# A change to a kernel

A Trainium2 kernel in raw Bass. Each change is traced through the code before it is run; then its result is given, and at the end why.

## The inputs

From the reference program:

~~~python
kernel_name = 'mk_gps_d1_gnn_r8_1d8c5e'
~~~

The reference program's inputs, by name, type and shape:

~~~text
x: float32 [2500, 1024]
src: int32 [42500]
dst: int32 [42500]
edge_weight: float32 [42500]
L0_gnn_W: float32 [1024, 1024]
L0_mix_Wq: float32 [1024, 1024]
L0_mix_bq: float32 [1024]
L0_mix_Wk: float32 [1024, 1024]
L0_mix_bk: float32 [1024]
L0_mix_Wv: float32 [1024, 1024]
L0_mix_bv: float32 [1024]
L0_mix_weights: float32 [16, 64, 64]
L0_ffn_w_gate: float32 [512, 1024]
L0_ffn_w_up: float32 [512, 1024]
L0_ffn_w_down: float32 [1024, 512]
~~~

## The kernel

This version passes the check below. Parts that the changes do not touch are left out, as marked.

~~~python
import numpy as np
import concourse.bass as bass
from concourse import mybir
F32 = mybir.dt.float32
F32R = mybir.dt.float32r
BF16 = mybir.dt.bfloat16
I32 = mybir.dt.int32
U32 = mybir.dt.uint32
ALU = mybir.AluOpType
ACT = mybir.ActivationFunctionType
AX = mybir.AxisListType
P = 128
NODES = 2500
EDGES = 42500
D = 1024
KT = D // P
INNER = 512
HEADS = 16
HD = D // HEADS
ROWS = 125
TILES = NODES // ROWS
GT = 4
GN = GT * ROWS
GROUPS = TILES // GT
LN_EPS = 1e-5
QUANT_EPS = 1e-5
ROUND = 1.5 * 2.0 ** 23
A_PITCH = 2560
CH_BLOCK = 8
PAIRS = CH_BLOCK // 2
FULL = EDGES // P
TAIL = EDGES - FULL * P
AHEAD = 2
PER_IT = 4
ITERS = 2 * GROUPS
BLOCKS = AHEAD + PER_IT * ITERS
CHUNKS = BLOCKS * CH_BLOCK
ROWS_C = CHUNKS + 2 * CH_BLOCK
assert CHUNKS * P >= EDGES
CT = ROWS_C // 4
SBUF_AT = 16640
SMALL_AT = SBUF_AT
KEYS_AT = SMALL_AT + 4096
W_AT = KEYS_AT + 5 * 4 * ROWS_C
S_AT = W_AT + 2 * 4 * KT * D
E_AT = S_AT + 4 * TILES * D
END_AT = 229368
def split_rows(eng, dst, src, sem):
    cut = 112
    eng.dma_start(dst[0:cut], src[0:cut]).then_inc(sem, 16)
    eng.dma_start(dst[cut:ROWS], src[cut:ROWS]).then_inc(sem, 16)
def layer_kernel(nc, x, src, dst, edge_weight, W, Wq, bq, Wk, bk, Wv, bv, mix_w, w_gate, w_up, w_down, out):
    A = nc.dram_tensor("A_dense", (A_PITCH, A_PITCH), F32).ap()
    key_d = nc.dram_tensor("key_rows", (ROWS_C, P), F32).ap()
    ew_d = nc.dram_tensor("weight_rows", (ROWS_C, P), F32).ap()
    xnT_d = nc.dram_tensor("xnT", (TILES, P, KT, ROWS), F32).ap()
    uT_d = nc.dram_tensor("uT", (2, P, KT, NODES), F32).ap()
    z_d = nc.dram_tensor("z", (NODES, D), F32).ap()
    r_d = nc.dram_tensor("r", (NODES, D), F32).ap()
    wT_d = nc.dram_tensor("ternary", (12, P, D), BF16).ap()
    cursor = {}
    def zone(label, at, end):
        cursor[label] = at
        def put(name, shape, dt=F32):
            size = 2 if dt == BF16 else 4
            here = cursor[label]
            cursor[label] = here + (int(np.prod(shape[1:])) * size + 31) // 32 * 32
            assert cursor[label] <= end, (name, cursor[label], end)
            return nc.alloc_sbuf_tensor_at(name, shape, dt, offset=here)
        return put
# ... lines 71 to 106 left out
    WH = wz("WH", [P, KT, D], F32R)
    WL = wz("WL", [P, KT, D], F32R)
    w1 = zone("W1", W_AT, S_AT)
    XT = w1("XT", [P, GT, KT, ROWS])
    iedge = w1("iedge", [P, 2, ROWS_C], I32)
    kT_sb = w1("kT_sb", [P, 8, P])
    X = zone("S1", S_AT, E_AT)("X", [P, TILES, D])
# ... lines 114 to 117 left out
    S = zone("S3", S_AT, E_AT)("S", [P, TILES, D])
# ... lines 119 to 126 left out
    XN = zone("E1a", at, END_AT)("XN", [P, 2, D])
# ... lines 128 to 151 left out
    SH = w3("SH", [P, 2, D], F32R)
    SL = w3("SL", [P, 2, D], F32R)
# ... lines 154 to 158 left out
    AH = [e3(f"AH{i}", [P, GN], F32R) for i in range(2)]
    AL = [e3(f"AL{i}", [P, GN], F32R) for i in range(2)]
# ... lines 161 to 168 left out
    PS = nc.alloc_psum_tensor("PS", [P, 8, 512], F32)
    PS16 = PS[:, :, :].bitcast(BF16)
    def two_banks(slot):
        return PS[:, 2 * slot:2 * slot + 2, :].rearrange("p b n -> p (b n)")
    def by_block(ap):
        return ap.rearrange("p (k n) -> p k n", k=KT)
    def sem(name):
        return nc.alloc_semaphore(name)
    def sems(name, n=2):
        return [sem(f"{name}{i}") for i in range(n)]
    HALF = TILES // 2
    Q_BLOCKS = ITERS * KT // 2
    ZX_END = 32 * (HALF + 1)
    s_Ar = sems("s_Ar", 2)
    s_Azero = sems("s_Azero", 2)
    s_acc = sems("s_acc", GT)
# ... lines 185 to 190 left out
    s_const = sem("s_const")
    s_edges = sem("s_edges")
    s_ew = sem("s_ew")
# ... lines 194 to 223 left out
    s_pair = sems("s_pair", 2)
# ... lines 225 to 228 left out
    s_r = sems("s_r", GT)
    s_rmv = sem("s_rmv")
    s_rout = sem("s_rout")
    s_row = sems("s_row", 2)
# ... lines 233 to 248 left out
    s_u = sems("s_u", 2)
    s_uev = sems("s_uev", 2)
    s_uout = sems("s_uout", 2)
# ... lines 252 to 269 left out
    s_xth = sems("s_xth", 2)
    s_xtl = sems("s_xtl", 2)
    s_xtr = sems("s_xtr", 2)
    s_z = sems("s_z", 2)
    s_zin = sem("s_zin")
    s_zx = sems("s_zx", 2)
    def product3(o, lh, ll, rh, rl, start, stop):
        nc.tensor.matmul(o, lh, rl, start=start, stop=False)
        nc.tensor.matmul(o, ll, rh, start=False, stop=False)
        return nc.tensor.matmul(o, lh, rh, start=False, stop=stop)
    def edge_pair(dve, pair, uses, block_slot, i):
        slot = i % 2
        row, wrow = (b[:, block_slot, 2 * i * P:(2 * i + 2) * P] for b in (keyrow, ewrow))
        dve.wait_ge(s_pair[slot], uses)
        for c in range(2):
            col = bass.ds(pair * 2 + c, 1)
            nc.vector.scalar_tensor_tensor(junk[:, slot, 2 * c:2 * c + 2, :].rearrange("p a n -> p (a n)"), row,
                                           key[:, col], wrow, ALU.is_equal, ALU.mult, accum_out=wtot[:, col])
        nc.vector.scalar_tensor_tensor(junk[:, slot, 4, :], row[:, 0:P], key[:, bass.ds(pair * 2, 1)],
                                       earlier[:, 1, :], ALU.is_equal, ALU.mult,
                                       accum_out=dup[:, bass.ds(pair * 2, 1)])
        nc.vector.scalar_tensor_tensor(junk[:, slot, 5:7, :].rearrange("p a n -> p (a n)"), row,
                                       key[:, bass.ds(pair * 2 + 1, 1)],
                                       earlier[:, :, :].rearrange("p a n -> p (a n)"), ALU.is_equal, ALU.mult,
                                       accum_out=dup[:, bass.ds(pair * 2 + 1, 1)]).then_inc(s_pair[slot], 1)
    def edge_flags(dve, b):
        for k in range(2):
            dve.wait_ge(s_pair[k], (b + 1) * (PAIRS // 2))
        cols = bass.ds(b * CH_BLOCK, CH_BLOCK)
        nc.vector.tensor_scalar(dup[:, cols], dup[:, cols], 1.0, None, ALU.min).then_inc(s_flags, 1)
    def wait_stage4(eng):
        for i in range(2):
            eng.wait_ge(s_zx[i], 32 * (HALF + 1))
            eng.wait_ge(s_xt[i], 16 * (TILES + 1))
            eng.wait_ge(s_xth[i], TILES + 1 - i)
            eng.wait_ge(s_xtl[i], TILES + 1 - i)
            eng.wait_ge(s_mm[i], TILES)
            eng.wait_ge(s_xout[i], 32 * HALF)
            eng.wait_ge(s_fout[i], 16 * 6)
# ... lines 309 to 315 left out
    def load_key_rows(eng, b, slot):
        for buf, dram in ((keyrow, key_d), (ewrow, ew_d)):
            eng.dma_start(buf[:, slot, :], dram[bass.ds(b * CH_BLOCK, CH_BLOCK), :].rearrange("(o c) p -> o (c p)", o=1)
                         .to_broadcast([P, CH_BLOCK * P])).then_inc(s_row[slot], 16)
    def load_row_block(eng, w, j):
        eng.dma_start(wst[:, j % 2, :], w[j * P:(j + 1) * P, :]).then_inc(s_wst[j % 2], 16)
# ... lines 322 to 324 left out
    def _(sp):
# ... lines 326 to 346 left out
        def load_group(g):
            sp.dma_start(xg[:, :, :, :].rearrange("p t k r -> p t (k r)"),
                         xnT_d[bass.ds(g * GT, GT)].rearrange("t p k r -> p t (k r)")).then_inc(s_xg, 16)
# ... lines 350 to 365 left out
        for b in range(AHEAD):
            for k in range(2):
                sp.wait_ge(s_pair[k], (b + 1) * (PAIRS // 2))
            load_key_rows(sp, b + AHEAD, b)
        def stage2_group(mat, g):
            it = g + mat * GROUPS
            for j in range(KT):
                if j:
                    out_u(mat, it, g, j - 1)
                elif isinstance(g, int) and g == 0:
                    if mat:
                        out_u(mat - 1, it - 1, GROUPS - 1, KT - 1)
                else:
                    out_u(mat, it - 1, g - 1, KT - 1)
                if j == 4:
                    for hl in (s_xgh, s_xgl):
                        sp.wait_ge(hl, it * GT + 2 * GT)
                    load_group((g + 2) % GROUPS)
                if j % 2:
                    b = it * PER_IT + AHEAD + j // 2
                    for k in range(2):
                        sp.wait_ge(s_pair[k], (b + 1) * (PAIRS // 2))
                    load_key_rows(sp, b + AHEAD, (j // 2) % 2)
        def out_u(mat, it, g, j):
            sp.wait_ge(s_uev[j % 2], it * (KT // 2) + j // 2 + 1)
            sp.dma_start(uT_d[mat, :, j, bass.ds(g * GN, GN)], usb[:, j % 2, :]).then_inc(s_uout[j % 2], 16)
        def load_tile(t, i):
            sp.dma_start(xt[:, i].rearrange("p k r -> p (k r)"),
                         xnT_d[bass.ds(t, 1)].rearrange("o p k r -> (o p) (k r)")).then_inc(s_xt[i], 16)
        def load_units(u, slot):
            for m in range(2):
                sp.dma_start(uu[:, slot, :, m, :], uT_d[m, :, bass.ds((u % GT) * 2, 2), bass.ds((u // GT) % GROUPS * GN, GN)]
                             ).then_inc(s_ut[slot], 16)
        for mat in range(2):
            stage2_group(mat, 0)
            with sp.Fori(1, GROUPS) as g:
                stage2_group(mat, g)
        out_u(1, ITERS - 1, GROUPS - 1, KT - 1)
        for i in range(2):
            sp.wait_ge(s_uout[i], Q_BLOCKS * 16)
            sp.wait_ge(s_u[i], Q_BLOCKS)
            sp.wait_ge(s_sq[i], Q_BLOCKS)
            sp.wait_ge(s_row[i], 32 * (BLOCKS // 2 + 1))
            sp.wait_ge(s_pair[i], BLOCKS * PAIRS // 2)
            sp.wait_ge(s_Azero[i], 8 * A_PITCH // P)
        load_tile(0, 0)
        def load_rows_of(w, n, j):
            rows, arrived, _ = row_blocks[n + j]
            sp.dma_start(rows, w[j * P:(j + 1) * P, :]).then_inc(arrived, 16)
        for k in range(2, 5):
            load_rows_of(W, 0, k)
        load_tile(1, 1)
# ... lines 418 to 450 left out
        def load_x(t, i):
            split_rows(sp, zx[:, i, :], x[bass.ds(t * ROWS, ROWS), :], s_zx[i])
        def load_rows(n):
            f, a = divmod(n % 12, 4)
            if f < 2:
                rows = (w_gate, w_up)[f][a * P:(a + 1) * P, :]
                sp.dma_start(fwb[:, n % 2, :], rows).then_inc(s_fw[n % 2], 16)
            else:
                rows = w_down[2 * a * P:2 * (a + 1) * P, :].rearrange("(b p) n -> p b n", p=P)
                sp.dma_start(fwb[:, n % 2, :].rearrange("p (b n) -> p b n", b=2), rows).then_inc(s_fw[n % 2], 16)
# ... lines 461 to 463 left out
        def stage4_tile(h, i, chunk):
            t = h * 2 + i
            nxt = (t + 2) % TILES
            sp.wait_ge(s_xth[i], h + HALF + 1)
            sp.wait_ge(s_xtl[i], h + HALF + 1)
            load_tile(nxt, i)
            if chunk is None and isinstance(h, int) and t < 6:
                for a in range(2):
                    sp.wait_ge(s_fabs, 2 * t + a + 1)
                    load_rows(2 * t + a + 2)
            if chunk is not None:
                if chunk + 2 < 12:
                    sp.wait_ge(s_fq16[i], chunk // 2 + 1)
                    load_rows(12 + chunk + 2)
                sp.wait_ge(s_fT[i], chunk // 2 + 1)
                sp.dma_start(wT_d[chunk], fTb[:, i, :]).then_inc(s_fout[i], 16)
            sp.wait_ge(s_z[i], h + 1)
            split_rows(sp, z_d[bass.ds(t * ROWS, ROWS), :], zx[:, i, :], s_xout[i])
            sp.wait_ge(s_xout[i], h * 32 + 32)
            load_x(nxt, i)
# ... lines 484 to 489 left out
        def load_A(s, g, i):
            sp.dma_start(Araw[:, i, :], A[bass.ds(s * ROWS, P), bass.ds(g * GN, GN)]).then_inc(s_Ar[i], 16)
# ... lines 492 to 501 left out
        def load_next_A(hh):
            for i in range(2):
                sp.wait_ge(s_hi5[i], hh + 1)
                sp.wait_ge(s_lo5[i], hh + 1)
                load_A(((hh + 1) % HALF) * 2 + i, (hh + 1) // HALF, i)
# ... lines 507 to 516 left out
        def load_r(t, i):
            split_rows(sp, rt[:, i, :], r_d[bass.ds(t * ROWS, ROWS), :], s_zx[i])
# ... lines 519 to 584 left out
        def load_z(g):
            split_rows(pool, zr[:, :, :], z_d[bass.ds(g * GN, GN), :].rearrange("(t r) d -> r t d", r=ROWS), s_zin)
        def store_r(g):
            split_rows(pool, r_d[bass.ds(g * GN, GN), :].rearrange("(t r) d -> r t d", r=ROWS), zr[:, :, :], s_rout)
# ... lines 589 to 605 left out
    def _(act):
# ... lines 607 to 626 left out
        def high_of_group_tile(n_group, t):
            nc.scalar.activation(xgH[:, bass.ds(n_group % 2, 1), :, t * ROWS:(t + 1) * ROWS]
                                 .rearrange("p o k r -> p (o k) r"), xg[:, t], ACT.Copy).then_inc(s_xgh, 1)
# ... lines 630 to 636 left out
        def high_of_rows(mat, j):
            act.wait_ge(s_wtr[j % 2], mat * (KT // 2) + j // 2 + 1)
            nc.scalar.activation(WH[:, :, j * P:(j + 1) * P], by_block(two_banks(j % 2)), ACT.Copy).then_inc(s_wh[j % 2], 1)
            load_row_block(act, (Wq, Wk, W)[mat + (j + 2) // KT], (j + 2) % KT)
        def evacuate_u(it, j):
            m = it * (KT // 2) + j // 2
            act.wait_ge(s_u[j % 2], m + 1)
            act.wait_ge(s_uout[j % 2], m * 16)
            nc.scalar.activation(usb[:, j % 2, :], PS[:, 6 + j % 2, 0:GN], ACT.Copy).then_inc(s_uev[j % 2], 1)
        def stage2_group(mat, g, own=False, ahead=False):
            it = g + mat * GROUPS
            if own:
                for j in range(2):
                    high_of_rows(mat, j)
            for j in range(KT):
                m = it * (KT // 2) + j // 2
                act.wait_ge(s_q[j % 2], m + 1)
                act.wait_ge(s_u[j % 2], m)
                bias = bqk[:, mat, j:j + 1]
                nc.scalar.activation(qH[:, j % 2, :], PS[:, 4 + j % 2, 0:GN], ACT.Identity, bias=bias)
                nc.scalar.activation(squares[:, j % 2, :], PS[:, 4 + j % 2, 0:GN], ACT.Square, bias=bias,
                                     accum_out=ssq[:, bass.ds(it * KT + j, 1)]).then_inc(s_sq[j % 2], 1)
                if own and j + 2 < KT:
                    high_of_rows(mat, j + 2)
                if ahead:
                    high_of_rows(mat + 1, j)
                if j:
                    evacuate_u(it, j - 1)
                elif not own:
                    evacuate_u(it - 1, KT - 1)
                if j == 0:
                    act.wait_ge(s_xg, it * 16 + 32)
                if j < GT:
                    high_of_group_tile(it + 1, j)
# ... lines 671 to 676 left out
            stage2_group(1, g)
        evacuate_u(ITERS - 1, KT - 1)
        def high_of_tile(i, m):
            act.wait_ge(s_xt[i], m * 16 + 16)
            act.wait_ge(s_mm[i], m)
            nc.scalar.activation(xtH[i][:, :, :], xt[:, i], ACT.Copy).then_inc(s_xth[i], 1)
        for k in range(KT):
            rows, arrived, count = row_blocks[k]
            act.wait_ge(arrived, count)
            nc.scalar.activation(WH[:, k, :], rows, ACT.Copy).then_inc(s_w2h, 1)
            if k == 0:
                high_of_tile(0, 0)
        act.wait_ge(s_norm, 2)
# ... lines 690 to 727 left out
        def high_of_sources(s, i, m):
            act.wait_ge(s_Ar[i], m * 16 + 16)
            act.wait_ge(s_pe5[i], m)
            nc.scalar.activation(AH[i][0:ROWS, :], Araw[0:ROWS, i, :], ACT.Copy)
            nc.scalar.activation(SH[0:ROWS, i, :], S[0:ROWS, bass.ds(s, 1), :].rearrange("p o n -> p (o n)"),
                                 ACT.Copy).then_inc(s_hi5[i], 1)
        def high_of_pair(g, h):
            for i in range(2):
                high_of_sources(h * 2 + i, i, g * HALF + h)
        def deviation(g):
            act.wait_ge(s_rmv, g + 1)
            nc.scalar.activation(std[0:ROWS, 0:GT], group_mv[0:ROWS, :, 1], ACT.Sqrt, bias=eps[0:ROWS, :]).then_inc(s_std, 1)
        def integers(g, d):
            act.wait_ge(s_rq[d % 2], g * (GT // 2) + d // 2 + 1)
            nc.scalar.activation(rq16[0:ROWS, bass.ds(g * GT + d, 1), :].rearrange("p o n -> p (o n)"),
                                 rc[0:ROWS, d % 2, :], ACT.Identity, bias=neg_round[0:ROWS, :]).then_inc(s_rq16[d % 2], 1)
        for i in range(2):
            act.wait_ge(s_mm[i], TILES)
        with act.Fori(0, HALF) as h:
            high_of_pair(0, h)
        with act.Fori(1, GROUPS) as g:
            high_of_pair(g, 0)
            deviation(g - 1)
            high_of_pair(g, 1)
            for d in range(GT):
                high_of_pair(g, 2 + d)
                integers(g - 1, d)
            with act.Fori(2 + GT, HALF) as h:
                high_of_pair(g, h)
        deviation(GROUPS - 1)
        def transposed_x(i, m):
            act.wait_ge(s_rtr[i], m + 1)
            act.wait_ge(s_q[i], Q_BLOCKS + m)
            nc.scalar.activation(rqT[:, i, :, 0:ROWS], by_block(PS16[:, 6, :])[:, :, 0:ROWS], ACT.Copy).then_inc(s_rqT[i], 1)
        def silu_gate(t, i, m):
            act.wait_ge(s_acc[i], GROUPS + m + 1)
            act.wait_ge(s_h[i], m)
            nc.scalar.activation(gate[0:ROWS, i, :], PS[0:ROWS, 2 * i, :], ACT.Silu,
                                 scale=g_back[0:ROWS, bass.ds(t, 1)]).then_inc(s_gate[i], 1)
        def ffn_tile(h, i):
            act.wait_ge(s_hq[i], h + 1)
            act.wait_ge(s_xtr[i], HALF + h)
            nc.scalar.activation(hq16[0:ROWS, i, :], hid[0:ROWS, i, :], ACT.Identity,
                                 bias=neg_round[0:ROWS, :]).then_inc(s_hq16[i], 1)
            silu_gate((h * 2 + i + 1) % TILES, 1 - i, h + i)
            transposed_x(i, h + 1)
            act.wait_ge(s_xtr[i], HALF + h + 1)
            act.wait_ge(s_u[i], Q_BLOCKS + h)
            nc.scalar.activation(hqT[:, i, :, 0:ROWS],
                                 PS16[:, 7, 0:512].rearrange("p (k n) -> p k n", k=4)[:, :, 0:ROWS],
                                 ACT.Copy).then_inc(s_xev[i], 1)
# ... lines 779 to 790 left out
    def _(dve):
# ... lines 792 to 820 left out
            for t in range(g * GT, (g + 1) * GT):
                i = t % 2
                if t >= 2:
                    dve.wait_ge(s_xtr[i], t // 2)
                nc.vector.tensor_scalar(XN[0:ROWS, i, :], X[0:ROWS, t, :], mv[0:ROWS, t, 0:1], rstd[0:ROWS, t:t + 1],
                                        ALU.subtract, ALU.mult).then_inc(s_xn[i], 1)
        dve.wait_ge(s_const, 6)
        dve.wait_ge(s_ew, 32)
        for b in range(AHEAD):
            dve.wait_ge(s_row[b], 32)
            for i in range(PAIRS):
                edge_pair(dve, b * PAIRS + i, b * (PAIRS // 2) + i // 2, b, i)
            edge_flags(dve, b)
        def low_of_group_tile(n_group, t, n):
            dve.wait_ge(s_xgh, n)
            cols = (bass.ds(n_group % 2, 1), slice(None), slice(t * ROWS, (t + 1) * ROWS))
            nc.vector.tensor_tensor(xgL[(slice(None),) + cols].rearrange("p o k r -> p (o k) r"), xg[:, t],
                                    xgH[(slice(None),) + cols].rearrange("p o k r -> p (o k) r").bitcast(F32),
                                    ALU.subtract).then_inc(s_xgl, 1)
        for t in range(GT):
            low_of_group_tile(0, t, t + 1)
        def low_of_rows(mat, j):
            dve.wait_ge(s_wh[j % 2], mat * (KT // 2) + j // 2 + 1)
            cols = slice(j * P, (j + 1) * P)
            nc.vector.tensor_tensor(WL[:, :, cols], by_block(two_banks(j % 2)), WH[:, :, cols].bitcast(F32),
                                    ALU.subtract).then_inc(s_wl[j % 2], 1)
        def stage2_group(mat, g, own=False, ahead=False):
            it = g + mat * GROUPS
            if own:
                for j in range(2):
                    low_of_rows(mat, j)
            for j in range(KT):
                m = it * (KT // 2) + j // 2
                dve.wait_ge(s_sq[j % 2], m + 1)
                nc.vector.scalar_tensor_tensor(qL[:, j % 2, :], PS[:, 4 + j % 2, 0:GN], bqk[:, mat, j:j + 1],
                                               qH[:, j % 2, :].bitcast(F32), ALU.add,
                                               ALU.subtract).then_inc(s_ql[j % 2], 1)
                if own and j + 2 < KT:
                    low_of_rows(mat, j + 2)
                if ahead:
                    low_of_rows(mat + 1, j)
                if j < GT:
                    low_of_group_tile(it + 1, j, it * GT + GT + j + 1)
                b = it * PER_IT + AHEAD + j // 2
                if j % 2 == 0:
                    dve.wait_ge(s_row[(j // 2) % 2], (it * (PER_IT // 2) + AHEAD // 2 + j // 4 + 1) * 32)
                for i in range(2):
                    edge_pair(dve, b * PAIRS + (j % 2) * 2 + i, b * (PAIRS // 2) + j % 2, (j // 2) % 2, (j % 2) * 2 + i)
                if j % 2:
                    edge_flags(dve, b)
        stage2_group(0, 0, own=True)
        with dve.Fori(1, GROUPS - 1) as g:
            stage2_group(0, g)
        stage2_group(0, GROUPS - 1, ahead=True)
        stage2_group(1, 0)
        with dve.Fori(1, GROUPS) as g:
            stage2_group(1, g)
        for i in range(2):
            dve.wait_ge(s_sq[i], ITERS * KT // 2)
        nc.vector.tensor_reduce(norms[:, 0, :], ssq[:, :].rearrange("p (m n) -> p m n", m=2), AX.X, ALU.add).then_inc(s_norm, 1)
        def low_of_tile(i, m):
            dve.wait_ge(s_xth[i], m + 1)
            nc.vector.tensor_tensor(xtL[i][:, :, :], xt[:, i], xtH[i][:, :, :].bitcast(F32), ALU.subtract).then_inc(s_xtl[i], 1)
        for k in range(KT):
# ... lines 885 to 924 left out
        dve.wait_ge(s_bv, 16)
        def stage4_tile(h, i):
            t = h * 2 + i
            v = two_banks(i)[0:ROWS]
            v_heads = v.rearrange("p (h n) -> p h n", h=HEADS)
            dve.wait_ge(s_mm[i], h + HALF + 1)
            nc.vector.tensor_tensor(v, v, bvb[0:ROWS, :], ALU.add).then_inc(s_vc, 1)
            for step, sums in enumerate((s_all, rs_all)):
                dve.wait_ge(s_vc, t * 3 + 1 + step)
                nc.vector.tensor_tensor(v_heads, v_heads, sums[0:ROWS, bass.ds(t, 1), :].rearrange("p o n -> p (o n)")[:, :, None]
                                        .to_broadcast([ROWS, HEADS, HD]), ALU.mult).then_inc(s_vc, 1)
            dve.wait_ge(s_vc, t * 3 + 3)
            dve.wait_ge(s_zx[i], h * 32 + 32)
            nc.vector.tensor_tensor(zx[0:ROWS, i, :], v, zx[0:ROWS, i, :], ALU.add).then_inc(s_z[i], 1)
        with dve.Fori(0, 3) as h:
            for i in range(2):
                low_of_tile(1 - i, h + HALF + i)
                stage4_tile(h, i)
        dve.wait_ge(s_fabs, 12)
        nc.vector.tensor_reduce(wsum[:, :], wabs[:, :].rearrange("p (f a) -> p f a", f=3), AX.X, ALU.add).then_inc(s_fs, 1)
        dve.wait_ge(s_ftot, 1)
        nc.vector.tensor_scalar(wq_sc[:, :, 0], PS[:, 4, 0:3], 1.0 / (INNER * D), QUANT_EPS, ALU.mult, ALU.max).then_inc(s_fc, 1)
        dve.wait_ge(s_fc, 1)
        nc.vector.reciprocal(wq_sc[:, :, 1], wq_sc[:, :, 0]).then_inc(s_fc, 1)
        dve.wait_ge(s_fc, 2)
        nc.vector.reciprocal(wq_sc[:, :, 2], wq_sc[:, :, 1]).then_inc(s_fc, 1)
        dve.wait_ge(s_fc, 3)
# ... lines 952 to 955 left out
                dve.wait_ge(s_fw[i], (h - 3) * 16 + 7 * 16)
                nc.vector.tensor_scalar(fwb[:, i, :], fwb[:, i, :], wq_sc[:, bass.ds(c // 4, 1), 1], 1.0,
                                        ALU.mult, ALU.min).then_inc(s_fm, 1)
                dve.wait_ge(s_fm, c + 1)
                nc.vector.tensor_scalar(fwb[:, i, :], fwb[:, i, :], -1.0, ROUND, ALU.max, ALU.add).then_inc(s_fr[i], 1)
                stage4_tile(h, i)
        for i in range(2):
            low_of_tile(1 - i, 9 + HALF + i)
            stage4_tile(9, i)
        def low_of_sources(s, i, m):
            dve.wait_ge(s_hi5[i], m + 1)
            nc.vector.tensor_tensor(AL[i][0:ROWS, :], Araw[0:ROWS, i, :], AH[i][0:ROWS, :].bitcast(F32), ALU.subtract)
            nc.vector.tensor_tensor(SL[0:ROWS, i, :], S[0:ROWS, bass.ds(s, 1), :].rearrange("p o n -> p (o n)"),
                                    SH[0:ROWS, i, :].bitcast(F32), ALU.subtract).then_inc(s_lo5[i], 1)
        def low_of_pair(g, h):
            for i in range(2):
                low_of_sources(h * 2 + i, i, g * HALF + h)
        def add_z(g):
            dve.wait_ge(s_zin, g * 32 + 32)
            for d in range(GT):
                if d < GT - 1:
                    dve.wait_ge(s_acc[d], g + 1)
                else:
                    dve.wait_ge(s_pe5[1], g * HALF + HALF)
                nc.vector.tensor_tensor(zr[0:ROWS, d, :], two_banks(d)[0:ROWS], zr[0:ROWS, d, :], ALU.add).then_inc(s_r[d], 1)
        def row_stats(g):
            for d in range(GT):
                dve.wait_ge(s_r[d], g + 1)
                for c in range(2):
                    nc.vector.bn_stats(stats[0:ROWS, d, c, :], zr[0:ROWS, d, c * 512:(c + 1) * 512]).then_inc(s_rst, 1)
            dve.wait_ge(s_rst, g * 8 + 8)
            dve.sem_inc(s_go2, 1)
            for d in range(GT):
                last = nc.vector.bn_aggr(group_mv[0:ROWS, d, :], stats[0:ROWS, d, :, :].rearrange("p c n -> p (c n)"))
            last.then_inc(s_rmv, 1)
        def inverse_deviation(g):
            dve.wait_ge(s_std, g + GROUPS + 1)
            nc.vector.reciprocal(rstd[0:ROWS, 0:GT], std[0:ROWS, 0:GT]).then_inc(s_rstd, 1)
            dve.wait_ge(s_rstd, g + GROUPS + 1)
        def quantise_r(g, d):
            i, n = d % 2, (g * GT + d) * 4
            c, back = rc[0:ROWS, i, :], x_back[0:ROWS, bass.ds(g * GT + d, 1)]
            dve.wait_ge(s_rq16[i], g * (GT // 2) + d // 2)
            nc.vector.tensor_scalar(c, zr[0:ROWS, d, :], group_mv[0:ROWS, d, 0:1], rstd[0:ROWS, d:d + 1],
                                    ALU.subtract, ALU.mult).then_inc(s_c5, 1)
            dve.wait_ge(s_c5, g * GT + d + 1)
            nc.vector.tensor_reduce(f_sc[0:ROWS, d:d + 1], c, AX.X, ALU.max, apply_absolute_value=True).then_inc(s_f6, 1)
            dve.wait_ge(s_f6, n + 1)
            nc.vector.tensor_scalar(back, f_sc[0:ROWS, d:d + 1], QUANT_EPS, 1.0 / 127.0, ALU.max, ALU.mult).then_inc(s_f6, 1)
            dve.wait_ge(s_f6, n + 2)
            dve.sem_inc(s_go2, 1)
            nc.vector.reciprocal(f_sc[0:ROWS, d:d + 1], back).then_inc(s_f6, 1)
            dve.wait_ge(s_f6, n + 3)
            nc.vector.tensor_scalar(c, c, f_sc[0:ROWS, d:d + 1], 127.0, ALU.mult, ALU.min).then_inc(s_f6, 1)
            dve.wait_ge(s_f6, n + 4)
            nc.vector.tensor_scalar(c, c, -128.0, ROUND, ALU.max, ALU.add).then_inc(s_rq[i], 1)
        with dve.Fori(0, HALF) as h:
            low_of_pair(0, h)
        with dve.Fori(1, GROUPS) as g:
            low_of_sources(0, 0, g * HALF)
            add_z(g - 1)
            low_of_sources(1, 1, g * HALF)
            row_stats(g - 1)
            low_of_pair(g, 1)
            inverse_deviation(g - 1)
            for d in range(GT):
                quantise_r(g - 1, d)
                low_of_pair(g, 2 + d)
            with dve.Fori(2 + GT, HALF) as h:
                low_of_pair(g, h)
        add_z(GROUPS - 1)
        row_stats(GROUPS - 1)
        inverse_deviation(GROUPS - 1)
        def scales_back(tiles):
            nc.vector.tensor_scalar(u_back[0:ROWS, tiles], x_back[0:ROWS, tiles], wq_sc[0:ROWS, 1, 2:3], None, ALU.mult)
            nc.vector.tensor_scalar(g_back[0:ROWS, tiles], x_back[0:ROWS, tiles], wq_sc[0:ROWS, 0, 2:3], None,
                                    ALU.mult).then_inc(s_fb, 1)
        def hidden(h, i):
# ... lines 1034 to 1036 left out
            dve.wait_ge(s_gate[i], h + 1)
            dve.wait_ge(s_q[i], Q_BLOCKS + h + 1)
            dve.wait_ge(s_hq16[i], h)
            nc.vector.scalar_tensor_tensor(hh, PS[0:ROWS, 2 * i + 1, :], u_back[0:ROWS, bass.ds(t, 1)], gate[0:ROWS, i, :],
# ... lines 1041 to 1052 left out
        def add_down(h, i):
            dve.wait_ge(s_u[i], Q_BLOCKS + h + 1)
            dve.wait_ge(s_uout[i], Q_BLOCKS * 16 + h * 32)
            dve.wait_ge(s_zx[i], ZX_END + h * 32 + 32)
            nc.vector.scalar_tensor_tensor(fin[0:ROWS, i, :], PS[0:ROWS, 4:6, :].rearrange("p b n -> p (b n)"),
                                           h_sc[0:ROWS, i, 2:3], rt[0:ROWS, i, :], ALU.mult, ALU.add).then_inc(s_z[i], 1)
        dve.wait_ge(s_rq[1], (TILES - GT) // 2)
        scales_back(slice(0, TILES - GT))
# ... lines 1061 to 1076 left out
    def _(pe):
        def transposes(slot, rows):
            for k in range(KT):
                last = nc.tensor.transpose(by_block(two_banks(slot))[:, k, :], rows[:, k * P:(k + 1) * P], ident[:, :])
            return last
# ... lines 1082 to 1099 left out
        def transpose_rows(mat, j):
            m = mat * (KT // 2) + j // 2
            pe.wait_ge(s_wst[j % 2], m * 16 + 16)
            pe.wait_ge(s_wh[j % 2], m)
            pe.wait_ge(s_wl[j % 2], m)
            transposes(j % 2, wst[:, j % 2, :]).then_inc(s_wtr[j % 2], 1)
        def maps(it, j):
            m = it * (KT // 2) + j // 2
            pe.wait_ge(s_ql[j % 2], m + 1)
            pe.wait_ge(s_uev[j % 2], m)
            product3(PS[:, 6 + j % 2, 0:GN], bdH[:, j, :], bdL[:, j, :], qH[:, j % 2, :], qL[:, j % 2, :],
                     True, True).then_inc(s_u[j % 2], 1)
        def stage2_group(mat, g, own=False, ahead=False):
            it = g + mat * GROUPS
            if own:
                for j in range(2):
                    transpose_rows(mat, j)
            pe.wait_ge(s_xgl, it * GT + GT)
            for j in range(KT):
                m = it * (KT // 2) + j // 2
                if own or mat and isinstance(g, int) and g == 0:
                    pe.wait_ge(s_wl[j % 2], mat * (KT // 2) + j // 2 + 1)
                pe.wait_ge(s_sq[j % 2], m)
                pe.wait_ge(s_ql[j % 2], m)
                cols = slice(j * P, (j + 1) * P)
                for k in range(KT):
                    rh, rl = (b[:, bass.ds(it % 2, 1), k, :].rearrange("p o n -> p (o n)") for b in (xgH, xgL))
                    last = product3(PS[:, 4 + j % 2, 0:GN], WH[:, k, cols], WL[:, k, cols], rh, rl,
                                    k == 0, k == KT - 1)
                last.then_inc(s_q[j % 2], 1)
                if own and j + 2 < KT:
                    transpose_rows(mat, j + 2)
                if ahead:
                    transpose_rows(mat + 1, j)
                if j:
                    maps(it, j - 1)
                elif not own:
                    maps(it - 1, KT - 1)
# ... lines 1138 to 1148 left out
        def tile_products(i, ready=None, half_ready=None):
            order = [(k, c) for k in range(KT) for c in range(2)]
            if half_ready:
                order = [(k, c) for c in range(2) for k in range(KT)]
            for k, c in order:
                if ready is not None and c == 0:
                    pe.wait_ge(ready, k + 1)
                if half_ready and k == 0:
                    half_ready(c)
                cols = slice(c * 512, (c + 1) * 512)
                last = product3(PS[0:ROWS, 2 * i + c, :], xtH[i][:, k, :], xtL[i][:, k, :], WH[:, k, cols],
                                WL[:, k, cols], k == 0, k == KT - 1)
            last.then_inc(s_mm[i], 1)
        pe.wait_ge(s_pad, 5)
        def map_sums(i, u):
            for jj in range(2):
                pe.wait_ge(s_phi[jj], u + 1)
                pe.wait_ge(s_scp[jj], u)
                for d in range(GT):
                    last = nc.tensor.matmul(PS[0:ROWS, 4 + jj, 2 * d:2 * d + 2], uu[:, i, jj, 0, d * ROWS:(d + 1) * ROWS],
                                            sel[:, :], start=True, stop=True)
                last.then_inc(s_s[jj], 1)
        for i in range(2):
            pe.wait_ge(s_xtl[i], 1)
# ... lines 1173 to 1180 left out
        def transpose_rows_v(j):
            rows, arrived, count = row_blocks[KT + j]
            pe.wait_ge(arrived, count)
            pe.wait_ge(s_wl[j % 2], KT + j // 2)
            transposes(2 + j % 2, rows).then_inc(s_wtr[j % 2], 1)
        def rows_of_half(c):
            for j in range(4 * c + 2 if c else 0, 4 * c + 6 if not c else KT):
                transpose_rows_v(j)
            for k in range(2):
                pe.wait_ge(s_wl[k], KT + 2 * c + 2)
# ... lines 1191 to 1196 left out
        with pe.Fori(1, 3) as h:
            for i in range(2):
                pe.wait_ge(s_xtl[i], h + HALF + 1)
                pe.wait_ge(s_z[i], h)
                tile_products(i)
        pe.wait_ge(s_fs, 1)
        nc.tensor.matmul(PS[:, 4, 0:3], earlier[:, 0, :], wsum[:, :], start=True, stop=True).then_inc(s_ftot, 1)
        pe.wait_ge(s_const, 7)
        with pe.Fori(3, 9) as h:
            for i in range(2):
                pe.wait_ge(s_xtl[i], h + HALF + 1)
                pe.wait_ge(s_z[i], h)
                tile_products(i)
                pe.wait_ge(s_fq16[i], h - 2)
                pe.wait_ge(s_fT[i], h - 3)
                for e in range(8):
                    last = nc.tensor.transpose(PS16[:, 6 + i, e * P:(e + 1) * P], fqb[:, i, e * P:(e + 1) * P], ident16[:, :])
                last.then_inc(s_ftr[i], 1)
        for i in range(2):
            pe.wait_ge(s_xtl[i], 9 + HALF + 1)
            pe.wait_ge(s_z[i], 9)
            tile_products(i)
        for i in range(2):
            pe.wait_ge(s_z[i], HALF)
            pe.wait_ge(s_fT[i], 6)
        pe.wait_ge(s_fc, 3)
        def sources(g, i, m, first, last_one):
            pe.wait_ge(s_lo5[i], m + 1)
            for d in range(GT):
                if first:
                    pe.wait_ge(s_r[d], g)
                rows = slice(d * ROWS, (d + 1) * ROWS)
                for c in range(2):
                    cols = slice(c * 512, (c + 1) * 512)
                    last = product3(PS[0:ROWS, 2 * d + c, :], AH[i][0:ROWS, rows], AL[i][0:ROWS, rows],
                                    SH[0:ROWS, i, cols], SL[0:ROWS, i, cols], first, last_one)
                if last_one and d < GT - 1:
                    last.then_inc(s_acc[d], 1)
            last.then_inc(s_pe5[i], 1)
        with pe.Fori(0, GROUPS) as g:
            for i in range(2):
                sources(g, i, g * HALF, i == 0, False)
            with pe.Fori(1, HALF - 1) as h:
                for i in range(2):
                    sources(g, i, g * HALF + h, False, False)
            for i in range(2):
                sources(g, i, g * HALF + HALF - 1, False, i == 1)
        for d in range(GT):
            pe.wait_ge(s_r[d], GROUPS)
        pe.wait_ge(s_wT, 48)
        def transpose_x(t, i, m):
            if i == 0:
                pe.wait_ge(s_rqT[1], m)
            else:
                pe.wait_ge(s_rqT[0], m + 1)
            for k in range(KT):
                last = nc.tensor.transpose(PS16[:, 6, k * P:k * P + ROWS],
                                           rq16[0:ROWS, bass.ds(t, 1), k * P:(k + 1) * P].rearrange("p o n -> p (o n)"),
                                           ident16[0:ROWS, 0:ROWS])
            last.then_inc(s_rtr[i], 1)
        def down_blocks(c, k):
            return wT[:, 2, 2 * c:2 * c + 2, :].rearrange("p a (b n) -> p (a b) n", b=2)[:, :, k * P:(k + 1) * P]
        def gate_up(i, m):
            pe.wait_ge(s_rqT[i], m + 1)
            pe.wait_ge(s_h[i], m)
            for c in range(2):
                for k in range(KT):
                    last = nc.tensor.matmul(PS[0:ROWS, 2 * i + c, :], rqT[:, i, k, 0:ROWS], wT[:, c, :, k * P:(k + 1) * P],
                                            start=k == 0, stop=k == KT - 1)
                if c == 0:
                    last.then_inc(s_acc[i], 1)
            last.then_inc(s_q[i], 1)
        def ffn_tile(h, i):
            gate_up(1 - i, h + i)
            transpose_x((h * 2 + i + 2) % TILES, i, h + 1)
            pe.wait_ge(s_hq16[i], h + 1)
            if i == 0:
                pe.wait_ge(s_xev[1], HALF + h)
            else:
                pe.wait_ge(s_xev[0], HALF + h + 1)
            for k in range(INNER // P):
                last = nc.tensor.transpose(PS16[:, 7, k * P:k * P + ROWS], hq16[0:ROWS, i, k * P:(k + 1) * P],
                                           ident16[0:ROWS, 0:ROWS])
            last.then_inc(s_xtr[i], 1)
            pe.wait_ge(s_xev[i], HALF + h + 1)
            if i == 0:
                pe.wait_ge(s_z[1], HALF + h)
            else:
                pe.wait_ge(s_z[0], HALF + h + 1)
            for c in range(2):
                for k in range(INNER // P):
                    last = nc.tensor.matmul(PS[0:ROWS, 4 + c, :], hqT[:, i, k, 0:ROWS], down_blocks(c, k),
                                            start=k == 0, stop=k == INNER // P - 1)
            last.then_inc(s_u[i], 1)
        for i in range(2):
            pe.wait_ge(s_rq16[i], (TILES - GT) // 2)
        transpose_x(0, 0, 0)
        gate_up(0, 0)
        transpose_x(1, 1, 0)
        for d in range(GT):
            ffn_tile(d // 2, d % 2)
        for i in range(2):
            pe.wait_ge(s_rq16[i], TILES // 2)
        with pe.Fori(GT // 2, HALF) as h:
            for i in range(2):
                ffn_tile(h, i)
    block_cm.__exit__(None, None, None)
_INS = ['x', 'src', 'dst', 'edge_weight', 'L0_gnn_W', 'L0_mix_Wq', 'L0_mix_bq', 'L0_mix_Wk', 'L0_mix_bk',
        'L0_mix_Wv', 'L0_mix_bv', 'L0_mix_weights', 'L0_ffn_w_gate', 'L0_ffn_w_up', 'L0_ffn_w_down']
def kernel(**inputs):
# ... lines 1307 to 1310 left out
    for name in _INS:
        a = np.ascontiguousarray(inputs[name])
        arrays["in_" + name] = a
        args.append(nc.dram_tensor("in_" + name, a.shape, mybir.dt.from_np(a.dtype), kind="ExternalInput").ap())
    args.append(nc.dram_tensor("out_r", (NODES, D), F32, kind="ExternalOutput").ap())
# ... lines 1316 to 1319 left out
~~~

## The check

Each version is built for the chip and then run in the instruction-level simulator with its race detector on. The run must end, and the outputs must be finite and agree with the reference within bounds. A version can fail by a data race, a semaphore race, a deadlock, NaN or inf, wrong values, a read of memory that it has not written, or a refusal by the build. The simulator fills memory that was never written with NaN and refuses most reads of bytes that still belong to an earlier tile.

## Change 1, to the kernel above

~~~diff
--- before.py
+++ after.py
@@ -273,6 +273,7 @@
     s_z = sems("s_z", 2)
     s_zin = sem("s_zin")
     s_zx = sems("s_zx", 2)
+    ORDER = (0, 2, 3, 1)
     def product3(o, lh, ll, rh, rl, start, stop):
         nc.tensor.matmul(o, lh, rl, start=start, stop=False)
         nc.tensor.matmul(o, ll, rh, start=False, stop=False)
@@ -400,15 +401,18 @@
             stage2_group(mat, 0)
             with sp.Fori(1, GROUPS) as g:
                 stage2_group(mat, g)
+        for k in range(2):
+            sp.wait_ge(s_pair[k], (BLOCKS - 1) * PAIRS // 2)
+        sp.wait_ge(s_row[0], 32 * (BLOCKS // 2 + 1))
+        load_tile(0, 0)
         out_u(1, ITERS - 1, GROUPS - 1, KT - 1)
         for i in range(2):
-            sp.wait_ge(s_uout[i], Q_BLOCKS * 16)
+            sp.wait_ge(s_row[i], 32 * (BLOCKS // 2 + 1))
+            sp.wait_ge(s_pair[i], BLOCKS * PAIRS // 2)
             sp.wait_ge(s_u[i], Q_BLOCKS)
             sp.wait_ge(s_sq[i], Q_BLOCKS)
-            sp.wait_ge(s_row[i], 32 * (BLOCKS // 2 + 1))
-            sp.wait_ge(s_pair[i], BLOCKS * PAIRS // 2)
+            sp.wait_ge(s_uout[i], Q_BLOCKS * 16)
             sp.wait_ge(s_Azero[i], 8 * A_PITCH // P)
-        load_tile(0, 0)
         def load_rows_of(w, n, j):
             rows, arrived, _ = row_blocks[n + j]
             sp.dma_start(rows, w[j * P:(j + 1) * P, :]).then_inc(arrived, 16)
@@ -680,6 +684,8 @@
             act.wait_ge(s_xt[i], m * 16 + 16)
             act.wait_ge(s_mm[i], m)
             nc.scalar.activation(xtH[i][:, :, :], xt[:, i], ACT.Copy).then_inc(s_xth[i], 1)
+        for i in range(2):
+            act.wait_ge(s_pair[i], BLOCKS * PAIRS // 2)
         for k in range(KT):
             rows, arrived, count = row_blocks[k]
             act.wait_ge(arrived, count)
@@ -747,8 +753,8 @@
             high_of_pair(0, h)
         with act.Fori(1, GROUPS) as g:
             high_of_pair(g, 0)
+            high_of_pair(g, 1)
             deviation(g - 1)
-            high_of_pair(g, 1)
             for d in range(GT):
                 high_of_pair(g, 2 + d)
                 integers(g - 1, d)
@@ -824,19 +830,20 @@
                     dve.wait_ge(s_xtr[i], t // 2)
                 nc.vector.tensor_scalar(XN[0:ROWS, i, :], X[0:ROWS, t, :], mv[0:ROWS, t, 0:1], rstd[0:ROWS, t:t + 1],
                                         ALU.subtract, ALU.mult).then_inc(s_xn[i], 1)
-        dve.wait_ge(s_const, 6)
-        dve.wait_ge(s_ew, 32)
-        for b in range(AHEAD):
-            dve.wait_ge(s_row[b], 32)
-            for i in range(PAIRS):
-                edge_pair(dve, b * PAIRS + i, b * (PAIRS // 2) + i // 2, b, i)
-            edge_flags(dve, b)
         def low_of_group_tile(n_group, t, n):
             dve.wait_ge(s_xgh, n)
             cols = (bass.ds(n_group % 2, 1), slice(None), slice(t * ROWS, (t + 1) * ROWS))
             nc.vector.tensor_tensor(xgL[(slice(None),) + cols].rearrange("p o k r -> p (o k) r"), xg[:, t],
                                     xgH[(slice(None),) + cols].rearrange("p o k r -> p (o k) r").bitcast(F32),
                                     ALU.subtract).then_inc(s_xgl, 1)
+        def first_edges():
+            dve.wait_ge(s_const, 6)
+            dve.wait_ge(s_ew, 32)
+            for b in range(AHEAD):
+                dve.wait_ge(s_row[b], 32)
+                for i in range(PAIRS):
+                    edge_pair(dve, b * PAIRS + i, b * (PAIRS // 2) + i // 2, b, i)
+                edge_flags(dve, b)
         for t in range(GT):
             low_of_group_tile(0, t, t + 1)
         def low_of_rows(mat, j):
@@ -849,6 +856,7 @@
             if own:
                 for j in range(2):
                     low_of_rows(mat, j)
+                first_edges()
             for j in range(KT):
                 m = it * (KT // 2) + j // 2
                 dve.wait_ge(s_sq[j % 2], m + 1)
@@ -875,6 +883,8 @@
         stage2_group(1, 0)
         with dve.Fori(1, GROUPS) as g:
             stage2_group(1, g)
+        for i in range(2):
+            dve.wait_ge(s_u[i], Q_BLOCKS)
         for i in range(2):
             dve.wait_ge(s_sq[i], ITERS * KT // 2)
         nc.vector.tensor_reduce(norms[:, 0, :], ssq[:, :].rearrange("p (m n) -> p m n", m=2), AX.X, ALU.add).then_inc(s_norm, 1)
@@ -936,12 +946,16 @@
             dve.wait_ge(s_vc, t * 3 + 3)
             dve.wait_ge(s_zx[i], h * 32 + 32)
             nc.vector.tensor_tensor(zx[0:ROWS, i, :], v, zx[0:ROWS, i, :], ALU.add).then_inc(s_z[i], 1)
-        with dve.Fori(0, 3) as h:
+        with dve.Fori(0, 2) as h:
             for i in range(2):
                 low_of_tile(1 - i, h + HALF + i)
                 stage4_tile(h, i)
+        low_of_tile(1, 2 + HALF)
+        stage4_tile(2, 0)
+        low_of_tile(0, 3 + HALF)
         dve.wait_ge(s_fabs, 12)
         nc.vector.tensor_reduce(wsum[:, :], wabs[:, :].rearrange("p (f a) -> p f a", f=3), AX.X, ALU.add).then_inc(s_fs, 1)
+        stage4_tile(2, 1)
         dve.wait_ge(s_ftot, 1)
         nc.vector.tensor_scalar(wq_sc[:, :, 0], PS[:, 4, 0:3], 1.0 / (INNER * D), QUANT_EPS, ALU.mult, ALU.max).then_inc(s_fc, 1)
         dve.wait_ge(s_fc, 1)
@@ -959,9 +973,9 @@
                 dve.wait_ge(s_fm, c + 1)
                 nc.vector.tensor_scalar(fwb[:, i, :], fwb[:, i, :], -1.0, ROUND, ALU.max, ALU.add).then_inc(s_fr[i], 1)
                 stage4_tile(h, i)
-        for i in range(2):
-            low_of_tile(1 - i, 9 + HALF + i)
-            stage4_tile(9, i)
+        low_of_tile(1, 9 + HALF)
+        stage4_tile(9, 0)
+        low_of_tile(0, 10 + HALF)
         def low_of_sources(s, i, m):
             dve.wait_ge(s_hi5[i], m + 1)
             nc.vector.tensor_tensor(AL[i][0:ROWS, :], Araw[0:ROWS, i, :], AH[i][0:ROWS, :].bitcast(F32), ALU.subtract)
@@ -972,17 +986,18 @@
                 low_of_sources(h * 2 + i, i, g * HALF + h)
         def add_z(g):
             dve.wait_ge(s_zin, g * 32 + 32)
-            for d in range(GT):
-                if d < GT - 1:
+            for d in ORDER:
+                if d != ORDER[-1]:
                     dve.wait_ge(s_acc[d], g + 1)
                 else:
                     dve.wait_ge(s_pe5[1], g * HALF + HALF)
                 nc.vector.tensor_tensor(zr[0:ROWS, d, :], two_banks(d)[0:ROWS], zr[0:ROWS, d, :], ALU.add).then_inc(s_r[d], 1)
-        def row_stats(g):
-            for d in range(GT):
+        def row_stats(g, tiles):
+            for d in tiles:
                 dve.wait_ge(s_r[d], g + 1)
                 for c in range(2):
                     nc.vector.bn_stats(stats[0:ROWS, d, c, :], zr[0:ROWS, d, c * 512:(c + 1) * 512]).then_inc(s_rst, 1)
+        def row_moments(g):
             dve.wait_ge(s_rst, g * 8 + 8)
             dve.sem_inc(s_go2, 1)
             for d in range(GT):
@@ -1009,14 +1024,20 @@
             nc.vector.tensor_scalar(c, c, f_sc[0:ROWS, d:d + 1], 127.0, ALU.mult, ALU.min).then_inc(s_f6, 1)
             dve.wait_ge(s_f6, n + 4)
             nc.vector.tensor_scalar(c, c, -128.0, ROUND, ALU.max, ALU.add).then_inc(s_rq[i], 1)
-        with dve.Fori(0, HALF) as h:
+        low_of_sources(0, 0, 0)
+        stage4_tile(9, 1)
+        low_of_sources(1, 1, 0)
+        with dve.Fori(1, HALF) as h:
             low_of_pair(0, h)
         with dve.Fori(1, GROUPS) as g:
             low_of_sources(0, 0, g * HALF)
             add_z(g - 1)
             low_of_sources(1, 1, g * HALF)
-            row_stats(g - 1)
-            low_of_pair(g, 1)
+            row_stats(g - 1, ORDER[:2])
+            low_of_sources(2, 0, g * HALF + 1)
+            row_stats(g - 1, ORDER[2:])
+            row_moments(g - 1)
+            low_of_sources(3, 1, g * HALF + 1)
             inverse_deviation(g - 1)
             for d in range(GT):
                 quantise_r(g - 1, d)
@@ -1024,7 +1045,8 @@
             with dve.Fori(2 + GT, HALF) as h:
                 low_of_pair(g, h)
         add_z(GROUPS - 1)
-        row_stats(GROUPS - 1)
+        row_stats(GROUPS - 1, ORDER)
+        row_moments(GROUPS - 1)
         inverse_deviation(GROUPS - 1)
         def scales_back(tiles):
             nc.vector.tensor_scalar(u_back[0:ROWS, tiles], x_back[0:ROWS, tiles], wq_sc[0:ROWS, 1, 2:3], None, ALU.mult)
@@ -1216,21 +1238,23 @@
             pe.wait_ge(s_xtl[i], 9 + HALF + 1)
             pe.wait_ge(s_z[i], 9)
             tile_products(i)
-        for i in range(2):
-            pe.wait_ge(s_z[i], HALF)
+        pe.wait_ge(s_z[0], HALF)
+        for i in range(2):
             pe.wait_ge(s_fT[i], 6)
         pe.wait_ge(s_fc, 3)
         def sources(g, i, m, first, last_one):
             pe.wait_ge(s_lo5[i], m + 1)
-            for d in range(GT):
+            for d in ORDER:
                 if first:
                     pe.wait_ge(s_r[d], g)
+                    if d == 1:
+                        pe.wait_ge(s_z[1], HALF)
                 rows = slice(d * ROWS, (d + 1) * ROWS)
                 for c in range(2):
                     cols = slice(c * 512, (c + 1) * 512)
                     last = product3(PS[0:ROWS, 2 * d + c, :], AH[i][0:ROWS, rows], AL[i][0:ROWS, rows],
                                     SH[0:ROWS, i, cols], SL[0:ROWS, i, cols], first, last_one)
-                if last_one and d < GT - 1:
+                if last_one and d != ORDER[-1]:
                     last.then_inc(s_acc[d], 1)
             last.then_inc(s_pe5[i], 1)
         with pe.Fori(0, GROUPS) as g:
@@ -1241,8 +1265,6 @@
                     sources(g, i, g * HALF + h, False, False)
             for i in range(2):
                 sources(g, i, g * HALF + HALF - 1, False, i == 1)
-        for d in range(GT):
-            pe.wait_ge(s_r[d], GROUPS)
         pe.wait_ge(s_wT, 48)
         def transpose_x(t, i, m):
             if i == 0:
@@ -1290,9 +1312,13 @@
             last.then_inc(s_u[i], 1)
         for i in range(2):
             pe.wait_ge(s_rq16[i], (TILES - GT) // 2)
+        for d in (0, 3):
+            pe.wait_ge(s_r[d], GROUPS)
         transpose_x(0, 0, 0)
         gate_up(0, 0)
         transpose_x(1, 1, 0)
+        for d in (1, 2):
+            pe.wait_ge(s_r[d], GROUPS)
         for d in range(GT):
             ffn_tile(d // 2, d % 2)
         for i in range(2):
~~~

### Trace

1. Hunks in order.
 - `ORDER = (0, 2, 3, 1)`: a new Python tuple.
 - SP: `load_tile(0, 0)` moves ahead of the last `out_u` and of the waits on s_u, s_sq, s_uout, s_Azero. It touches xt slot 0 and s_xt[0].
 - ACT: an s_pair wait before the WH rows; `high_of_pair(g, 1)` before `deviation(g - 1)`.
 - DVE: the first edge blocks become `first_edges()`, run after two `low_of_rows`; an s_u wait before norms; wsum before `stage4_tile(2, 1)`; `stage4_tile(9, 1)` between `low_of_sources(0, 0, 0)` and `(1, 1, 0)`; `add_z` follows ORDER; `row_stats` is split.
 - PE: the s_z[1] wait moves to d == 1; `sources` follows ORDER, which changes which s_acc[d] is incremented; the s_r waits before stage 6 are split up.

2. SP load. ITERS = 10, BLOCKS = 2 + 40 = 42. The last `stage2_group` trip (it = 9, j = 7) has b = 36 + 2 + 3 = 41 and already waits s_pair[k] >= 84, so the new wait at 41 * 4 // 2 = 82 adds nothing but holds nothing up. s_row[0] >= 32 * 22 = 704: blocks 0 to 43 are loaded, 22 per slot, two DMAs of 16 each, so 704 is reached. What xt[:, 0] lies over is partly left out (layout). Likewise whether xtH[0] could meet the last usb store or the slot-1 row prefetch. The printed lines do not decide it.

3. ACT and DVE after stage 2. Does `high_of_tile(0, 0)` overtake a PE read of qH? `evacuate_u(ITERS - 1, 7)` waits s_u[1] >= 40, and the call for j = 6 waits s_u[0] >= 40; those increments sit on the last maps products, so PE has read qH and qL. DVE gains the same s_u wait before it can write xtL. These closed orders rest on completion increments.

4. `first_edges()` after `low_of_rows`. Could DVE stall others? `low_of_rows(0, 0)` needs s_wh[0] >= 1 from ACT's `high_of_rows`, which needs s_wtr from PE transposes of wst. On SP, the AHEAD loop waits s_pair >= 2 and 4, met by `first_edges`. For SP to be needed earlier, wst or xg loads would have to follow that loop; `high_of_rows` reloads wst from ACT's own queue, and its first two loads are left out. No cycle shows among the printed lines.

5. wsum moved up. `stage4_tile(2, 1)` needs s_mm[1] >= 13, that is PE `tile_products(1)` at h = 2, which comes before PE's `s_fs` wait and needs s_xtl[1] >= 13. `low_of_tile(1, 12)` supplies that before the wsum reduce. s_fabs >= 12 comes from work tied to the loads at t < 6: SP's t = 5 call waits s_fabs 11 and 12 before its s_z[1] wait, and load 11 is issued by t = 4, after s_z[1] >= 2. So DVE's new position is not shown to wait on itself. PSUM bank 4 is not bank 2 or 3.

6. `stage4_tile(9, 1)` behind `low_of_sources(0, 0, 0)`. DVE now waits s_hi5[0] >= 1, which needs ACT to pass s_mm >= 20 and s_Ar[0] >= 16. s_mm[1] = 20 needs s_xtl[1] >= 20 (`low_of_tile(1, 19)`) and s_z[1] >= 9 (h = 8), both earlier. s_Ar[0] needs `load_A` on SP. Does SP run its own stage-4 tile for t = 19 first? That call waits s_z[1] >= 10, which this same `stage4_tile(9, 1)` supplies. If so, a cycle. The calls around `load_A` are left out, so this stays open.

7. Stage 5, group boundary, g = 1. ACT `high_of_pair(1, 0)` feeds `low_of_sources(0, 0, 10)`; `add_z(0)` gives s_r[d] = 1; PE's `sources` at m = 10 passes; s_pe5[0] = 11 lets ACT run the m = 11 half; DVE's `low_of_sources(2, 0, 11)` follows. s_rmv does not depend on ACT's `deviation`, so moving `high_of_pair(g, 1)` forward makes no loop. AL[0] is rewritten only after s_hi5[0] >= 12, which followed s_pe5[0] >= 11. The rst count is still 8 per group.

8. `add_z` against `sources`. The last product of the group is d = 1 of i = 1 and raises s_pe5[1] to g * 10 + 10; `add_z` waits on that for d = 1 and on s_acc[0], s_acc[2], s_acc[3] >= g + 1 for the others. The pair agrees with itself. After five groups: s_acc = (5, 0, 5, 5), where the former `d < GT - 1` gave (5, 5, 5, 0).

9. Who else waits on s_acc? ACT's `silu_gate`, untouched: `act.wait_ge(s_acc[i], GROUPS + m + 1)` for i in 0, 1. The GROUPS term counts the five increments from `sources`. PE's `gate_up(i, m)` adds one per call: `if c == 0: last.then_inc(s_acc[i], 1)`.
 - Slot 0: 5 + 1 = 6 after `gate_up(0, 0)`; the wait for m = 0 is 6. Met.
 - Slot 1: 0 + 1 = 1 after `gate_up(1, 0)`; the wait for m = 0 is 6. Not met.
 Can later `gate_up(1, m)` calls bring it to 6? ACT's `ffn_tile(0, 0)` calls `silu_gate(1, 1, 0)` and stops there. PE's `ffn_tile(0, 0)` does `gate_up(1, 0)` and `transpose_x(2, 0, 1)`, then needs `s_hq16[0] >= 1`, already issued by ACT just before. It transposes hq16 into bank 7 and waits `s_xev[0] >= HALF + 1`, which ACT gives only after `silu_gate`. PE stops there with s_acc[1] = 1. DVE's `hidden` for slot 1 waits s_gate[1], also behind ACT. All three stand still.

10. Could another increment fill s_acc[1]? The semaphore is allocated as `sems("s_acc", GT)`, and the passing counts, 5 from `sources` plus m + 1 from `gate_up`, match GROUPS + m + 1 exactly, so no further increment was part of it. Nothing in the diff adds one.

11. The split s_r waits, briefly. `transpose_x` writes bank 6 and `gate_up(0, 0)` banks 0 and 1, after s_r[3] and s_r[0] >= 5; banks 2 to 5 are used after s_r[1] and s_r[2] >= 5. Every reused bank is covered.

12. Weighing. The possible cycle of step 6 would come earlier in the run but hangs on lines left out. Step 9 is certain on every schedule: slot 1 of `silu_gate` waits for 6 on a semaphore that stops at 1. Both end the same way. Possible overlays around xtH (step 2) are undecided. The forecast is a hang at the latest in the first feed-forward tile.

Verdict before the run: it deadlocks (chance of passing: 3 in 100).

### Result

The version deadlocked.

~~~text
DeadlockException: Deadlock detected!
simulate(): machine quiescent with 5 timeline(s) still parked — deadlock:
  Core 0: ACT waits for PE, PE waits for ACT.
  The program has branches, so an instruction said to be still to come may never run.
  Core 0: ACT is stuck at I-2593 (EventSemaphore, just before kernel.py:771): s_acc1 (Sem105) is 1 and must be >= 6. PE I-8224 (Matmult, kernel.py:1286) would add 1, but comes 56 instructions after I-8163, where PE is stuck; 1 more instruction would add to it.
  Core 0: PE is stuck at I-8163 (EventSemaphore, just before kernel.py:1310): s_xev0 (Sem229) is 10 and must be >= 11. ACT I-2600 (Activation, kernel.py:782) would add 1, but comes 5 instructions after I-2593, where ACT is stuck; 2 more instructions would add to it.
  Core 0: SP is stuck at I-8572 (FusedRegOps, just before kernel.py:50): s_z0 (Sem250) is 10 and must be >= 11. DVE I-5253 (TensorScalarPtr, kernel.py:1079) would add 1, but comes 16 instructions after I-5224, where DVE is stuck; 2 more instructions would add to it.
  Core 0: DVE is stuck at I-5224 (EventSemaphore, just before kernel.py:1062): s_gate1 (Sem141) is 0 and must be >= 1. ACT I-2594 (Activation, kernel.py:771) would add 1, but comes 1 instruction after I-2593, where ACT is stuck; 2 more instructions would add to it.
  Core 0: PL is stuck at I-8524 (EventSemaphore, just after kernel.py:51): barrier_Pool_Activation_PE_DVE_SP_gather (Sem96) is 0 and must be >= 4. SP I-8521 (Drain) would add 1, but comes 21 instructions after I-8572, where SP is stuck; 3 more instructions would add to it.
~~~

## Trying a fix

Step 9 found it: ACT's `s_acc1` is 1, must be >= 6, and PE's `s_xev0` at 10 of 11 waits behind it. `for d in ORDER` with `ORDER[-1]` = 1 set it off. `silu_gate` must drop GROUPS for that slot; the order itself stays.

~~~diff
--- before.py
+++ after.py
@@ -767,5 +767,5 @@
             nc.scalar.activation(rqT[:, i, :, 0:ROWS], by_block(PS16[:, 6, :])[:, :, 0:ROWS], ACT.Copy).then_inc(s_rqT[i], 1)
         def silu_gate(t, i, m):
-            act.wait_ge(s_acc[i], GROUPS + m + 1)
+            act.wait_ge(s_acc[i], m + 1 if i == ORDER[-1] else GROUPS + m + 1)
             act.wait_ge(s_h[i], m)
             nc.scalar.activation(gate[0:ROWS, i, :], PS[0:ROWS, 2 * i, :], ACT.Silu,
~~~

Slot 1 now waits for m + 1, and `gate_up(1, m)` raises `s_acc[1]` by one per call, so its first wait is met at 1; slot 0 still counts 5 + 1. Each increment sits on the completed c == 0 product. `add_z` needs no mending. The remaining risk is in what the hang hid: later feed-forward tiles and final values. The run had already passed stage 5 and the split `s_r` waits, which favours a pass. Chance of passing: 88 in 100.

The patched version passed the check.

The pass confirms the fix with the new order kept: with `ORDER[-1]` = 1 all of `s_acc[1]` comes from `gate_up`, so m + 1 is its exact count. It cures the fault and gives up nothing. "`silu_gate` must drop GROUPS" is too strong: `sources` could instead raise `s_acc[1]` once per group, on its last `c == 0` product of d = 1, and by the counts the old wait would then be met with GROUPS kept (not run). No hunk was tested alone; the patched version was not run on a chip.

## Why change 1 failed

The rule, from the code, is that a `wait_ge` needs increments that add up to at least the value it names. In the passing kernel the guard `d < GT - 1` protected the wait of `silu_gate`: tile 1 was not the last, so `sources` raised its semaphore once per group. A chip would hang too: the Trainium skill on hangs counts unsatisfiable semaphore waits among the usual causes (not run).

The trace in hindsight. The forecast of a hang was right. Steps 8 and 9 decided it, and both hold.

Step 6 left open a cycle at `stage4_tile(9, 1)`, resting on unprinted lines around `load_A`. The run came through to the feed-forward tiles, so that doubt is settled, as is step 4's about `first_edges()`. Step 2 left the overlay around `xt` and `xtH` open; the message is silent on it, and the patched version passed the check with the earlier `load_tile(0, 0)` in place.

To carry over. When a change alters how many increments a semaphore gets, recount every wait on that semaphore, including waits in stages that the diff does not touch.
